# A change to a kernel

A Trainium2 kernel in raw Bass. Each change is traced through the code before it is run; then its result is given, and at the end why.

## The inputs

From the reference program:

~~~python
kernel_name = 'mk_gnn_resnorm_d2_gnn_r8_756aa2'
~~~

The reference program's inputs, by name, type and shape:

~~~text
x: float32 [12500, 256]
src: int32 [212500]
dst: int32 [212500]
edge_attr_4: float32 [212500, 4]
edge_attr_8: float32 [212500, 8]
node_vec1: float32 [12500, 1]
L0_gnn_sc_w0: float32 [64, 64]
L0_gnn_sc_w1: float32 [64, 64]
L0_gnn_lin1_w0: float32 [64, 64]
L0_gnn_lin1_w1: float32 [64, 64]
L0_gnn_fc_w1: float32 [8, 64]
L0_gnn_fc_w2: float32 [64, 256]
L0_gnn_lin2_w00: float32 [64, 64]
L0_gnn_lin2_w01: float32 [64, 64]
L0_gnn_lin2_w10: float32 [64, 64]
L0_gnn_lin2_w11: float32 [64, 64]
L1_gnn_lin_w: float32 [256, 256]
L1_gnn_att: float32 [8, 64]
L1_gnn_ln_w: float32 [256]
L1_gnn_ln_b: float32 [256]
~~~

## The kernel

This version passes the check below. Parts that the changes do not touch are left out, as marked.

~~~python
import math
from contextlib import ExitStack
import concourse.bass as bass
from concourse import mybir
from concourse.alu_op_type import AluOpType as ALU
F32 = mybir.dt.float32
I32 = mybir.dt.int32
ACT = mybir.ActivationFunctionType
AX = mybir.AxisListType.X
P = 128
NODES = 12500
EDGES = 212500
FEAT = 256
MUL = 64
# ... lines 15 to 20 left out
NODES_PAD = NODE_TILES * P
TILES = 14
HALF = TILES // 2
GROUP = TILES * P
GROUPS = 2 * math.ceil(EDGES / GROUP / 2)
EDGES_PAD = GROUPS * GROUP
PER_ROW = EDGES_PAD // P
WINDOW = 128
TABLE = NODES_PAD + WINDOW
# ... lines 30 to 33 left out
TURN = 4
SUB_TURN = 3
RUN = 3
SUB = RUN * P
ROWS = 32
GROUP_SUBS = 4
SUB_TILES = GROUP_SUBS * RUN
SUB_GROUPS = math.ceil(EDGES / (GROUP_SUBS * SUB))
SUBS = SUB_GROUPS * GROUP_SUBS
SUM_WIDE = 10 * MUL
SUB_META = 6 * GROUP_SUBS * RUN
WIN_ROWS = (SUB_GROUPS + 2) * P
ATT_GROUPS = math.ceil(EDGES / GROUP)
# ... lines 47 to 74 left out
def wait_alone(eng, sem, value):
    eng.wait_ge(sem, value)
    eng.nop(nofuse=True)
class Phase:
    def __init__(self, nc, name, kept=None):
        self.nc, self.name, self.stack, self.sems, self.kept = nc, name, ExitStack(), [], kept
# ... lines 81 to 87 left out
    def sb(self, name, shape, dt=F32):
        return self.stack.enter_context(self.nc.sbuf_tensor(f"{self.name}_{name}", shape, dt))
    def ps(self, name, shape, dt=F32):
        return self.stack.enter_context(self.nc.psum_tensor(f"{self.name}_{name}", shape, dt))
    def sem(self, name):
        owner = self if self.kept is None else self.kept
        s = owner.stack.enter_context(self.nc.semaphore(f"{self.name}_{name}"))
        owner.sems.append(s)
        return s
# ... lines 97 to 99 left out
        first = 0
# ... lines 101 to 372 left out
def convolve_edges(nc, io, c, y, sums):
    with Phase(nc, "conv") as ph:
# ... lines 375 to 382 left out
        sel = ph.sb("sel", [P, 2, TILES, WINDOW])
# ... lines 384 to 412 left out
        with Phase(nc, "conv_r") as rs:
# ... lines 414 to 421 left out
            def one_round():
                place()
                with nc.Block() as block:
# ... lines 425 to 517 left out
                    def _(act):
# ... lines 519 to 533 left out
                        def pair(i, first, last):
                            if first:
                                silu(0, 0, True)
                            for b in range(2):
                                g = 2 * i + b
                                for k in range(TILES):
# ... lines 540 to 545 left out
                                    nc.scalar.activation(mids[:, s, 0:4], raw[:, s, 0:4], ACT.Copy,
                                                         scale=ea[:, b, 4 * k:4 * k + 1]).then_inc(ad_done, 1)
# ... lines 548 to 622 left out
def convolve_in_order(nc, io, c, y, sums, kept):
    PAIRS = SUB_TILES // 2
# ... lines 625 to 627 left out
    with Phase(nc, "sub", kept) as ph:
# ... lines 629 to 637 left out
        sel = ph.sb("sel", [P, SUB_TURN, SUB_TILES, 4, ROWS])
        mids = ph.sb("mids", [P, DEPTH, 8, MUL])
        agg_s = ph.sb("agg_s", [P, SUB_TURN, GROUP_SUBS, 4 * MUL])
        row_no = ph.sb("row_no", [P, 1])
# ... lines 642 to 653 left out
        numbered, stepped, set_up = ph.sem("numbered"), ph.sem("stepped"), ph.sem("set_up")
        cleared, cleared_es = ph.sem("cleared"), ph.sem("cleared_es")
        meta_in = [ph.sem(f"meta_in{b}") for b in range(SUB_TURN)]
        rows_in = [[ph.sem(f"rows_in{b}_{u}") for u in range(PAIRS)] for b in range(SUB_TURN)]
        h_done, silu_done, w_done = ph.sem("h_done"), ph.sem("silu_done"), ph.sem("w_done")
        rel_done, sel_done, mids_done = ph.sem("rel_done"), ph.sem("sel_done"), ph.sem("mids_done")
# ... lines 660 to 662 left out
        def has(i, b, d):
            return type(i) is not int or 0 <= SUB_TURN * i + b + d < SUB_GROUPS
        with nc.Block(no_gpsimd_drain=True) as block:
# ... lines 666 to 735 left out
            def _(pe):
# ... lines 737 to 755 left out
                def add_up(g, b, i, k):
# ... lines 757 to 766 left out
                    for m in (1, 2, 3, 0):
                        w, of = (4 * MUL, x[:, 0:4]) if m == 0 else (2 * MUL, x[:, 3 + m::4 - m])
# ... lines 769 to 787 left out
                def turn(i):
# ... lines 789 to 796 left out
                    for b in range(SUB_TURN):
# ... lines 798 to 800 left out
                        more = has(i, b, 1)
                        after, after_i = (b + 1) % SUB_TURN, i + (b + 1) // SUB_TURN
# ... lines 803 to 843 left out
            def _(dve):
# ... lines 845 to 912 left out
                def turn(i):
# ... lines 914 to 918 left out
                    for b in range(SUB_TURN):
# ... lines 920 to 922 left out
                        more = has(i, b, 1)
                        after, after_i = (b + 1) % SUB_TURN, i + (b + 1) // SUB_TURN
# ... lines 925 to 934 left out
def end_convolution(nc, io, c, sums, x1, xpa, att, chunks, kept=None):
    loads = 3 if chunks == 4 else 2
    OUT_AT = 5
    TURN = OUT_AT + 1
    TURNED = 4
    PAIR = 2 * BATCH
    with Phase(nc, f"mid{chunks}", kept) as ph:
# ... lines 942 to 964 left out
        psum_s = [ph.ps(f"s{b}", [P, TURNED, P]) for b in range(2)]
# ... lines 966 to 970 left out
        rows_in = [[ph.sem(f"rows_in{b}_{j}") for j in range(BATCH if chunks == 5 else 0)] for b in range(2)]
# ... lines 972 to 1036 left out
        with nc.Block(no_gpsimd_drain=chunks == 5) as block:
# ... lines 1038 to 1103 left out
                                mm = nc.tensor.transpose(psum_s[n % 2][:, q], parts[q], c["ident"][:])
# ... lines 1105 to 1150 left out
            def _(act):
                def pair(i, first, last):
                    def step(t, n, exists):
# ... lines 1154 to 1158 left out
                        if exists(4):
                            b, j = place_of(n - 4)
                            act.wait_ge(aggr_done, t - 3)
                            nc.scalar.activation(std[:, b, j:j + 1], mean_var[:, b, j, 1:2], ACT.Sqrt,
                                                 bias=c["ln_eps"][:]).then_inc(std_done, 1)
# ... lines 1164 to 1243 left out
def source_maxima(nc, io, c, att, scores):
    with Phase(nc, "maxima") as ph:
        src = ph.sb("src", [P, PER_ROW], I32)
        dst = ph.sb("dst", [P, PER_ROW], I32)
# ... lines 1248 to 1269 left out
        rows_in = [[ph.sem(f"rows_in{b}_{k}") for k in range(TILES)] for b in range(2)]
        idx_done, unpacked, vec, turned = ph.sem("idx_done"), ph.sem("unpacked"), ph.sem("vec"), ph.sem("turned")
# ... lines 1272 to 1276 left out
        with nc.Block() as block:
# ... lines 1278 to 1307 left out
            def _(dve):
# ... lines 1309 to 1321 left out
                def pair(i, first, last):
# ... lines 1323 to 1326 left out
                    for b in range(2):
                        g = 2 * i + b
                        for k in range(TILES):
                            dve.wait_ge(rows_in[b][k], 16 * (i + 1))
# ... lines 1331 to 1343 left out
                for n, (of, marks, back) in enumerate(((own, starts, False), (best, ends, True))):
# ... lines 1345 to 1349 left out
                    nc.vector.tensor_copy(broken8[:], broken[:].to_broadcast([P, HEADS])).then_inc(carried, 1)
                    dve.wait_ge(turned, 2 * n + 1)
# ... lines 1352 to 1358 left out
                    dve.wait_ge(turned, 2 * n + 2)
# ... lines 1360 to 1373 left out
            def _(pe):
                for n in range(2):
                    pe.wait_ge(carried, 2 * n + 1)
                    nc.tensor.transpose(psum_t[0:HEADS, 0:P], tail[:], c["ident"][:])
                    nc.tensor.transpose(psum_b[0:HEADS, 0:P], broken8[:], c["ident"][:]).then_inc(turned, 1)
                    pe.wait_ge(carried, 2 * n + 2)
                    nc.tensor.transpose(psum_c[:, 0:HEADS], carry_t[:], c["ident"][0:HEADS, 0:HEADS])\
                        .then_inc(turned, 1)
def attend_edges(nc, io, c, xpa, att, scores, sums):
    with Phase(nc, "att") as ph:
# ... lines 1384 to 1389 left out
        sel = ph.sb("sel", [P, 2, TILES, WINDOW])
        sel_t = ph.sb("sel_t", [WINDOW, TILES, P])
# ... lines 1392 to 1394 left out
        psum_s = ph.ps("s", [WINDOW, 4, 4, P])
        psum_i = ph.ps("i", [P, 512])
        psum_a = [ph.ps(f"a{b}", [P, 512]) for b in range(2)]
        meta_in = [ph.sem(f"meta_in{b}") for b in range(2)]
        rows_in = [[ph.sem(f"rows_in{b}_{k}") for k in range(TILES)] for b in range(2)]
        rel_done, sel_done, turned = ph.sem("rel_done"), ph.sem("sel_done"), ph.sem("turned")
        turned_copied, ai_done = ph.sem("turned_copied"), ph.sem("ai_done")
# ... lines 1402 to 1405 left out
        def one_round():
            place()
            with nc.Block() as block:
                @block.sync
                def _(sp):
                    def pair(i, first, last):
                        for b in range(2):
                            g = 2 * i + b
                            if not first:
                                wait_alone(sp, msg_done, TILES * (g - 1))
                                wait_alone(sp, ai_done, g - 1)
                            sp.dma_start(ids[:, b], io["ids"][bass.ds(g, 1)].rearrange("o p k -> (o p) k"))\
                                .then_inc(meta_in[b], 16)
                            sp.dma_start(sc[:, b], scores[bass.ds(g * GROUP, GROUP), :]
                                         .rearrange("(p k) (m h) -> p k m h", p=P, m=2)).then_inc(meta_in[b], 16)
                            at = sp.value_load(c["start_i"][0:1, bass.ds(g, 1)], min_val=0, max_val=NODES_PAD)
                            sp.dma_start(ai[:, b], att[bass.ds(at, WINDOW), HEADS:2 * HEADS]).then_inc(meta_in[b], 16)
                    in_pairs(sp, GROUPS, pair)
                @block.gpsimd
                def _(pool):
# ... lines 1426 to 1432 left out
                    def pair(i, first, last):
                        for b in range(2):
                            g = 2 * i + b
                            wait_alone(pool, meta_in[b], 48 * (i + 1))
                            for k in range(TILES):
                                if not first:
                                    wait_alone(pool, agg_done, TILES * (g - 2) + k + 1)
                                nc.gpsimd.indirect_dma_start(xg[:, b, k], None, xpa,
                                                             bass.IndirectOffsetOnAxis(ids[:, b, k:k + 1], 0))\
                                    .then_inc(rows_in[b][k], 16)
# ... lines 1443 to 1449 left out
                    for b in range(2):
                        for k in range(TILES):
                            pool.wait_ge(rows_in[b][k], 16 * GROUPS // 2)
                @block.tensor
                def _(pe):
                    def turn(g, b, first):
                        wait_alone(pe, sel_done, g + 1)
                        if not first:
                            wait_alone(pe, turned_copied, g)
                        for k in range(TILES):
                            last_mm = nc.tensor.transpose(psum_s[:, k // 4, k % 4], sel[:, b, k], c["ident"][:])
                        last_mm.then_inc(turned, 1)
                    def spread(g, b, i, first):
                        pe.wait_ge(turned_copied, g + 1)
                        pe.wait_ge(meta_in[b], 48 * (i + 1))
                        if not first:
                            pe.wait_ge(raw_done, g)
                        for k in range(TILES):
                            last_mm = nc.tensor.matmul(psum_i[:, k * HEADS:(k + 1) * HEADS], sel_t[:, k], ai[:, b],
                                                       start=True, stop=True, skip_group_check=True)
                        last_mm.then_inc(ai_done, 1)
# ... lines 1471 to 1489 left out
                def _(act):
                    def turn_out(g, first):
                        act.wait_ge(turned, g + 1)
                        if not first:
                            act.wait_ge(ai_done, g)
                        for q in range(math.ceil(TILES / 4)):
                            size = min(4, TILES - 4 * q)
                            last = nc.scalar.activation(sel_t[:, 4 * q:4 * q + size], psum_s[:, q, 0:size], ACT.Copy)
                        last.then_inc(turned_copied, 1)
                    def exponent(g, b, i, first):
                        act.wait_ge(below_done, g + 1)
                        for k in range(TILES):
                            act.wait_ge(rows_in[b][k], 16 * (i + 1))
# ... lines 1503 to 1505 left out
                    def copy_out(g, b, first):
# ... lines 1507 to 1509 left out
                        nc.scalar.activation(agg_s[:, b], psum_a[b][:, 0:FEAT + HEADS], ACT.Copy).then_inc(copied, 1)
# ... lines 1511 to 1525 left out
                def _(dve):
                    def select(g, b, i, first):
                        dve.wait_ge(meta_in[b], 48 * (i + 1))
                        nc.vector.tensor_scalar(rel[:], ids[:, b, TILES:2 * TILES], c["start_b"][:, bass.ds(g, 1)],
                                                None, ALU.subtract).then_inc(rel_done, 1)
                        dve.wait_ge(rel_done, g + 1)
                        if not first:
                            dve.wait_ge(agg_done, TILES * (g - 1))
                        nc.vector.tensor_tensor(sel[:, b], rel[:].unsqueeze(2).to_broadcast([P, TILES, WINDOW]),
                                                c["ramp"][:].unsqueeze(1).to_broadcast([P, TILES, WINDOW]),
                                                ALU.is_equal).then_inc(sel_done, 1)
                    def logits(g, b, first):
                        dve.wait_ge(ai_done, g + 1)
# ... lines 1539 to 1543 left out
                        flat = "p k m h -> p (k m h)"
# ... lines 1545 to 1550 left out
                        nc.vector.tensor_tensor(below[:], leaky[:, :, 0], leaky[:, :, 1],
                                                ALU.subtract).then_inc(below_done, 1)
                    def pair(i, first, last):
# ... lines 1554 to 1556 left out
                        for b in range(2):
                            g = 2 * i + b
                            last_g = last and b == 1
                            for k in range(TILES):
                                if k == 0:
                                    dve.wait_ge(prob_done, g + 1)
                                dve.wait_ge(rows_in[b][k], 16 * (i + 1))
                                x = xg[:, b, k, 0:FEAT].rearrange("p (h d) -> p h d", h=HEADS)
                                nc.vector.tensor_tensor(
                                    x, x, xg[:, b, k, FEAT:].unsqueeze(2).to_broadcast([P, HEADS, HEAD_DIM]),
# ... lines 1567 to 1571 left out
                    in_pairs(dve, GROUPS, pair)
            ph.clear()
        rounds(nc, c, one_round)
# ... lines 1575 to 1595 stand in the diff
        first_row = ph.sb("first_row", [1, P])
        change = ph.sb("change", [P, 2, TILES])
        any_change = ph.sb("any_change", [P, 2])
# ... lines 1599 to 1623 left out
        rstd = ph.sb("rstd", [P, 2])
        pre = ph.sb("pre", [P, 2, FEAT])
        bias = ph.sb("bias", [P, 1])
# ... lines 1627 to 1632 stand in the diff
        psum_prob = ph.ps("prob", [P, 512])
        psum_own = ph.ps("dve", [P, 512])
        psum_a = [ph.ps(f"a{b}", [P, 512]) for b in range(2)]
        meta_in = [ph.sem(f"meta_in{b}") for b in range(TURN)]
# ... lines 1637 to 1644 stand in the diff
        best_done, ahead_done, own_carried = ph.sem("best_done"), ph.sem("ahead_done"), ph.sem("own_carried")
        raw_done, leaky_done, below_done, prob_done = (ph.sem(n) for n in ("raw", "leaky", "below", "prob_done"))
        handed, drop_part, drop_done = (ph.sem(n) for n in ("handed", "drop_part", "drop_done"))
# ... lines 1648 to 1659 left out
        ramp = psum_own[:, 0:WINDOW]
        marks = psum_own[:, WINDOW:WINDOW + 2 * HEADS * LINE].rearrange("p (d h k) -> p d h k", d=2, h=HEADS)
        mine = psum_i[:, 0:TILES * HEADS].rearrange("p (k h) -> p k h", k=TILES)
        prob = psum_prob[:, 0:TILES * HEADS].rearrange("p (k h) -> p k h", k=TILES)
        def has(i, b, d):
            return type(i) is not int or 0 <= TURN * i + b + d < ATT_GROUPS
        with nc.Block(no_gpsimd_drain=True) as block:
            @block.sync
            def _(sp):
                def start_of(g):
                    return sp.value_load(c["start_i"][0:1, bass.ds(g, 1)], min_val=0, max_val=NODES_PAD)
                def load(g, b, first):
# ... lines 1672 to 1679 stand in the diff
                def load_x(g, b, first):
                    if not first:
                        wait_alone(sp, pre_done, g - 1)
                    at = start_of(g)
                    sp.dma_start(x_rows[:, b % 2], x1[bass.ds(at, WINDOW), :]).then_inc(x_in[b % 2], 16)
                def store(g, b, first):
# ... lines 1686 to 1689 left out
                    sp.dma_start(out_dram[bass.ds(at, WINDOW), :], res[:, b % 2]).then_inc(stored, 16)
                def weights():
# ... lines 1692 to 1694 left out
                    sp.dma_start(x1[NODES_PAD:TABLE, :], zeros[:, 0:FEAT]).then_inc(cleared, 16)
                def turn(i):
# ... lines 1697 to 1708 left out
                    if type(i) is int and i > 1:
                        for g in range(TURN * i, ATT_GROUPS + 2):
                            if g < ATT_GROUPS:
                                load_x(g, g % TURN, False)
                            store(g - 2, (g - 2) % TURN, False)
                        sp.wait_ge(stored, 16 * ATT_GROUPS)
                in_turns(sp, ATT_GROUPS, TURN, turn, 2)
            @block.gpsimd
            def _(pool):
                nc.gpsimd.iota(row_no[:], [[0, 1]], base=0, channel_multiplier=1,
                               allow_small_or_imprecise_dtypes=True).then_inc(numbered, 1)
                def turn(i):
                    for b in range(TURN):
# ... lines 1722 to 1731 stand in the diff
                in_turns(pool, ATT_GROUPS, TURN, turn)
                for b in range(TURN):
# ... lines 1734 to 1743 stand in the diff
                        last_mm = nc.tensor.matmul(psum_i[:, k * HEADS:(k + 1) * HEADS], sel_t[:, k], ai[:, b],
                                                   start=True, stop=True, skip_group_check=True)
                    if half == 1:
                        last_mm.then_inc(ai_done, 1)
                def turn_ends(g, first):
# ... lines 1749 to 1752 left out
                    for d, of in enumerate((ahead[:, :, TILES], back[:, :, 1])):
                        nc.tensor.transpose(psum_m[0:HEADS, 2 * d], of, c["ident"][:])
                        last_mm = nc.tensor.transpose(psum_m[0:HEADS, 2 * d + 1], broken[:, d], c["ident"][:])
                    last_mm.then_inc(ends_turned, 1)
                def spread_chains(g, b):
                    wait_alone(pe, chained, g + 1)
                    for d, of in enumerate((chain_f[:, b % 2, 0:P], chain_b[:, 1:P + 1])):
                        last_mm = nc.tensor.transpose(spread_carries[:, d * HEADS:(d + 1) * HEADS], of,
                                                      c["ident"][0:HEADS, 0:HEADS])
                    last_mm.then_inc(carries, 1)
                def hand_on(g, b, second):
# ... lines 1764 to 1767 left out
                    nc.tensor.matmul(psum_hand[:, 0:WIDE], hand_col[:, b:b + 1], agg_s[:, (b - 1) % 2],
                                     start=True, stop=True, skip_group_check=True)
                    nc.tensor.matmul(psum_hand[:, WIDE:WIDE + HEADS], c["ident"][:, P - 1:P],
# ... lines 1771 to 1778 stand in the diff
                    mm = nc.tensor.matmul(psum_a[b % 2][:, 0:WIDE], sel[:, b, k], xg[:, b, k], start=(k == 0),
                                     stop=(k == TILES - 1 and not has(i, b, -1)), skip_group_check=True)
                    if k % 2 == 1:
                        mm.then_inc(agg_done, 2)
                def turn(i):
                    if type(i) is int and i == 0:
# ... lines 1785 to 1790 stand in the diff
                        spread(0, 0, 0, 1, True)
                    for b in range(TURN):
                        g = TURN * i + b
                        if not has(i, b, 0):
                            break
                        more = has(i, b, 1)
                        after, after_i = (b + 1) % TURN, i + (b + 1) // TURN
                        for k in range(TILES):
                            if k == 2 and has(i, b, -1):
# ... lines 1800 to 1805 stand in the diff
                                spread(g + 1, after, after_i, 0, False)
                                spread(g + 1, after, after_i, 1, False)
                            if is_pair(i, 0) and b == 1 and k == 0:
# ... lines 1809 to 1817 left out
                            pe.wait_ge(agg_done, TILES)
                            pe.nop().then_inc(summed, 1)
                in_turns(pe, ATT_GROUPS, TURN, turn)
            @block.scalar
            def _(act):
                def take_own(g, b, i, first):
                    act.wait_ge(rows_in[b], 16 * TILES * (i + 1))
                    if not first:
# ... lines 1826 to 1840 stand in the diff
                        act.wait_ge(msg_done, TILES * g)
                    nc.scalar.activation(xg[:, b, :, FEAT:], below[:], ACT.Exp)
                    nc.scalar.activation(prob, below[:], ACT.Exp).then_inc(prob_done, 1)
                def copy_out(g, b):
                    act.wait_ge(summed, g + 1)
                    nc.scalar.activation(agg_s[:, b % 2], psum_a[b % 2][:, 0:WIDE], ACT.Copy).then_inc(copied, 1)
                def root(ready):
                    act.wait_ge(var_done, ready)
                    nc.scalar.activation(std[:], mean_var[:, :, 1], ACT.Sqrt, bias=c["ln_eps"][:]).then_inc(std_done, 1)
                def powers(g, b):
                    act.wait_ge(normed, g + 1)
                    nc.scalar.activation(low[:], psum_a[b % 2][:, 0:FEAT], ACT.Relu, scale=-1.0, bias=below_one[:])\
                        .then_inc(low_done, 1)
                    act.wait_ge(low_done, g + 1)
                    nc.scalar.activation(power[:], low[:], ACT.Exp, scale=-1.0).then_inc(power_done, 1)
                def results(g, b, free):
                    act.wait_ge(bias_done, g + 2)
                    if not free:
                        act.wait_ge(stored, 16 * (g - 1))
                    nc.scalar.activation(res[:, b % 2], pre[:, b % 2], ACT.Identity, scale=rstd[:, 1:2],
# ... lines 1861 to 1870 stand in the diff
                        if not has(i, b, 0):
                            break
                        more = has(i, b, 1)
                        after, after_i = (b + 1) % TURN, i + (b + 1) // TURN
                        if has(i, b, -1):
# ... lines 1876 to 1882 stand in the diff
                            root(2 * g - 1)
                            powers(g - 1, (b - 1) % TURN)
                            if has(i, b, -2):
                                results(g - 2, (b - 2) % TURN, not has(i, b, -4))
                        if more:
                            exponent(g + 1, after, False)
                    if type(i) is int and i > 0:
                        g, b = ATT_GROUPS - 1, (ATT_GROUPS - 1) % TURN
# ... lines 1891 to 1898 left out
            def _(dve):
                nc.vector.memset(psum_own[:], NEG).then_inc(set_up, 1)
                nc.vector.memset(own[:], NEG).then_inc(set_up, 1)
                nc.vector.memset(hand[:], 0.0).then_inc(set_up, 1)
                nc.vector.memset(chain_b[:], NEG).then_inc(set_up, 1)
                nc.vector.memset(chain_f[:], NEG).then_inc(set_up, 1)
                nc.vector.tensor_copy(first_row[:], c["ident"][0:1, :]).then_inc(set_up, 1)
                nc.vector.memset(below_one[:], -1.0).then_inc(set_up, 1)
                nc.vector.memset(mean_var[:], 1.0).then_inc(set_up, 1)
                nc.vector.memset(zeros[:], 0.0).then_inc(zeroed, 1)
                dve.wait_ge(set_up, 8)
                nc.vector.tensor_copy(ramp, c["ramp"][:]).then_inc(set_up, 1)
                nc.vector.tensor_tensor(step_f[:, 1:], c["start_b"][:, 1:], c["start_b"][:, 0:GROUPS - 1],
                                        ALU.subtract).then_inc(stepped, 1)
                dve.wait_ge(stepped, 1)
# ... lines 1914 to 1924 stand in the diff
                    nc.vector.tensor_scalar(ln_b[:], psum_a[1][:, FEAT:2 * FEAT], -1.0, None, ALU.add)\
# ... lines 1926 to 1932 stand in the diff
                                            None, ALU.subtract).then_inc(rel_done, 1)
                    dve.wait_ge(rel_done, g + 1)
                    if not first:
                        dve.wait_ge(agg_done, TILES * (g - TURN + 1))
                    nc.vector.tensor_tensor(sel[:, b], rel[:].unsqueeze(2).to_broadcast([P, TILES, WINDOW]),
# ... lines 1938 to 1944 stand in the diff
                    nc.vector.memset(own[:, :, 0], NEG)
                    dve.wait_ge(changes, g + 1)
                    nc.vector.tensor_reduce(any_change[:], change[:], AX, ALU.max).then_inc(broke, 1)
                    for d in range(2):
                        nc.vector.tensor_scalar(marks[:, d, :, 1:TILES + 1],
                                                change[:, d:d + 1].to_broadcast([P, HEADS, TILES]), NEG, None,
                                                ALU.mult)
                    nc.vector.tensor_copy(hand_col[:, b:b + 1], hand[:, bass.ds(g, 1)])
                    dve.wait_ge(broke, g + 1)
                    nc.vector.tensor_scalar(broken[:], any_change[:].unsqueeze(2).to_broadcast([P, 2, HEADS]), NEG,
                                            None, ALU.mult).then_inc(prepared, 1)
                def scan(to, of, d, initial=NEG):
# ... lines 1957 to 1989 left out
                def logits(g, b, first):
                    dve.wait_ge(ai_done, g + 1)
# ... lines 1992 to 1997 left out
                    flat = "p k m h -> p (k m h)"
# ... lines 1999 to 2034 left out
                def centre(g, b):
                    nc.vector.scalar_tensor_tensor(out=rows_of(b), in0=rows_of(b), scalar=mean_var[:, 0, 0:1],
                                                   in1=ln_w[:], op0=ALU.subtract, op1=ALU.mult).then_inc(centred, 1)
# ... lines 2038 to 2055 left out
                def fall(g, b):
                    dve.wait_ge(handed, g)
                    nc.vector.tensor_tensor(drop[:], psum_hand[:, WIDE:WIDE + HEADS], tops[0:1, b, 0],
                                            ALU.subtract).then_inc(drop_part, 1)
# ... lines 2060 to 2077 left out
                def turn(i):
# ... lines 2079 to 2087 left out
                    for b in range(TURN):
# ... lines 2089 to 2091 left out
                        more = has(i, b, 1)
                        after, after_i = (b + 1) % TURN, i + (b + 1) // TURN
# ... lines 2094 to 2150 left out
def end_attention(nc, io, c, heads, x1, out_dram):
    with Phase(nc, "end") as ph:
# ... lines 2153 to 2168 left out
        bias = ph.sb("bias", [P, 2, BATCH])
        psum_ln = ph.ps("ln", [P, 512])
        ln_in, one_set, ln_spread, ln_made = ph.sem("ln_in"), ph.sem("one_set"), ph.sem("ln_spread"), ph.sem("ln_made")
        rows_in = [ph.sem(f"rows_in{b}") for b in range(2)]
# ... lines 2173 to 2179 left out
        flat = "p j f -> p (j f)"
        with nc.Block() as block:
            @block.sync
            def _(sp):
                sp.dma_start(ln_row[:, 0:FEAT], io["ln_w"].rearrange("(o f) -> o f", o=1)).then_inc(ln_in, 16)
                sp.dma_start(ln_row[:, FEAT:], io["ln_b"].rearrange("(o f) -> o f", o=1)).then_inc(ln_in, 16)
                def load(s, b):
                    sp.dma_start(rows[:, b].rearrange(flat), batch_rows(heads, s)).then_inc(rows_in[b], 16)
                    sp.dma_start(xn[:, b].rearrange(flat), batch_rows(x1, s)).then_inc(x_in[b], 16)
                def store(s, b):
                    wait_alone(sp, out_done, s + 1)
                    sp.dma_start(batch_rows(out_dram, s), res[:, b].rearrange(flat)).then_inc(stored[b], 16)
# ... lines 2192 to 2219 left out
            def _(act):
# ... lines 2221 to 2224 left out
                def norm(to, of, n, sem):
                    for j in range(BATCH):
                        nc.scalar.activation(to[:, j], of[:, j], ACT.Identity, scale=rstd[:, n, j:j + 1],
                                             bias=bias[:, n, j:j + 1]).then_inc(sem, 1)
                def pair(i, first, last):
                    for b in range(2):
# ... lines 2231 to 2240 left out
                        for j in range(BATCH):
                            a = nc.scalar.activation(res[:, b, j], pre[:, j], ACT.Identity,
                                                     scale=rstd[:, 1, j:j + 1], bias=bias[:, 1, j:j + 1])
# ... lines 2244 to 2246 left out
            def _(dve):
# ... lines 2248 to 2262 left out
                def pair(i, first, last):
                    for b in range(2):
                        s = 2 * i + b
                        dve.wait_ge(rows_in[b], 16 * (i + 1))
# ... lines 2267 to 2302 left out
def gnn(nc, io, out):
# ... lines 2304 to 2307 left out
    sub_sums = scratch("sub_sum_rows", [WIN_ROWS, SUM_WIDE])
    heads = scratch("head_rows", [TABLE, FEAT + HEADS])
    x1 = scratch("x1_rows", [TABLE, FEAT])
    xpa = scratch("xpa_rows", [NODES_PAD, FEAT + HEADS])
    att = scratch("att_rows", [TABLE, 2 * HEADS])
    scores = scratch("score_rows", [EDGES_PAD, 2 * HEADS])
    with ExitStack() as ctx:
        def keep(name, shape, dt=F32):
            return ctx.enter_context(nc.sbuf_tensor(name, shape, dt))
        c = {
# ... lines 2318 to 2328 left out
            "node_row": keep("node_row", [P, NODE_TILES], I32),
# ... lines 2330 to 2332 left out
            "start_i": keep("start_i", [1, GROUPS], I32), "start_b": keep("start_b", [P, GROUPS]),
        }
        project_sources(nc, io, c, y, att)
        fit = nc.values_load(c["fit"][0:1, 0:1], min_val=0, max_val=4 * NODES_PAD)
        with nc.If(fit < WINDOW):
            nc.all_engine_barrier()
            with Phase(nc, "fit") as kept:
                convolve_in_order(nc, io, c, y, sub_sums, kept)
                end_convolution(nc, io, c, sub_sums, x1, xpa, att, 5, kept)
                attend_in_order(nc, io, c, xpa, att, x1, out, kept)
        with nc.Else():
            nc.all_engine_barrier()
            clear_tables(nc, [sums, heads])
            start_windows(nc, c, "start1")
            convolve_edges(nc, io, c, y, sums)
            end_convolution(nc, io, c, sums, x1, xpa, att, 4)
            start_windows(nc, c, "start2")
            source_maxima(nc, io, c, att, scores)
            attend_edges(nc, io, c, xpa, att, scores, heads)
            end_attention(nc, io, c, heads, x1, out)
def laid_out(inputs):
    import numpy as np
    a = {k: np.ascontiguousarray(v) for k, v in inputs.items()}
# ... lines 2356 to 2364 left out
    src, dst = edges(a["src"], 0), edges(a["dst"], NODES)
    dst_before = np.concatenate([np.full(1, -1, dst.dtype), dst[:-1]])
    dst_after = np.concatenate([dst[1:], np.full(1, -1, dst.dtype)])
    grouped = (GROUPS, P, TILES)
# ... lines 2369 to 2377 left out
    scalars = edges(a["edge_attr_8"], 0).reshape(GROUPS, P, 2, HALF, SCALARS).transpose(2, 4, 0, 3, 1)
    return {
        "x": x, "x_t": np.ascontiguousarray(x[:, order].reshape(BATCHES, P, BATCH, FEAT).transpose(3, 0, 2, 1))
        .reshape(FEAT, NODES_PAD),
        "node_factor": np.ascontiguousarray(factor.reshape(BATCHES, P, BATCH).transpose(1, 0, 2))
        .reshape(P, NODE_TILES),
        "first_dst": np.ascontiguousarray(dst[::GROUP]), "last_dst": np.ascontiguousarray(dst[GROUP - 1::GROUP]),
        "sub_first": np.ascontiguousarray(sub_dst[:, 0]), "sub_last": np.ascontiguousarray(sub_dst[:, -1]),
        "sub_meta": np.ascontiguousarray(np.concatenate([
            by_partition(a["src"], 0), by_partition(a["dst"], NODES),
            np.ascontiguousarray(by_partition(a["edge_attr_4"], 0)).view(np.int32)], axis=2)),
# ... lines 2389 to 2395 stand in the diff
        "edge_attr": np.ascontiguousarray(edges(a["edge_attr_4"], 0).reshape(GROUPS, P, TILES * 4)),
        "edge_scalars_t": np.ascontiguousarray(scalars).reshape(2 * SCALARS, EDGES_PAD // 2),
        "sc_w0": a["L0_gnn_sc_w0"], "sc_w1": a["L0_gnn_sc_w1"],
# ... lines 2399 to 2402 left out
        "lin_w": a["L1_gnn_lin_w"], "lin_w_t": np.ascontiguousarray(a["L1_gnn_lin_w"].T),
        "att_t": np.ascontiguousarray(a["L1_gnn_att"].T),
        "ln_w": a["L1_gnn_ln_w"], "ln_b": a["L1_gnn_ln_b"],
    }
def kernel(**inputs):
# ... lines 2408 to 2411 left out
    io = {name[3:-5]: nc.dram_tensor(name, v.shape, mybir.dt.from_np(v.dtype), kind="ExternalInput").ap()
# ... lines 2413 to 2417 left out
~~~

## The check

Each version is built for the chip and then run in the instruction-level simulator with its race detector on. The run must end, and the outputs must be finite and agree with the reference within bounds. A version can fail by a data race, a semaphore race, a deadlock, NaN or inf, wrong values, a read of memory that it has not written, or a refusal by the build. The simulator fills memory that was never written with NaN and refuses most reads of bytes that still belong to an earlier tile.

## Change 1, to the kernel above

~~~diff
--- before.py
+++ after.py
@@ -1575,21 +1575,20 @@
 def attend_in_order(nc, io, c, xpa, att, x1, out_dram, kept):
     LINE = TILES + 2
     WIDE = FEAT + HEADS
+    QUARTS = math.ceil(TILES / 4)
+    FLIGHT = 4
     PARTS = ((0, 4), (4, 8), (8, 11), (11, 14))
     with Phase(nc, "ord", kept) as ph:
         meta = ph.sb("meta", [P, TURN, 4 * TILES], I32)
         ids = meta[:, :, 0:2 * TILES]
         near = meta[:, :, 2 * TILES:].rearrange("p b (d k) -> p b d k", d=2)
         ai = ph.sb("ai", [WINDOW, TURN, HEADS])
-        targets = ph.sb("targets", [WINDOW, TURN, TILES * P], I32)
         xg = ph.sb("xg", [P, TURN, TILES, WIDE])
         agg_s = ph.sb("agg_s", [P, 2, WIDE])
         rel = ph.sb("rel", [P, TILES])
         sel = ph.sb("sel", [P, TURN, TILES, WINDOW])
         sel_t = ph.sb("sel_t", [WINDOW, TILES, P])
         row_no = ph.sb("row_no", [P, 1])
-        below_row = ph.sb("below_row", [P, GROUPS])
-        one = ph.sb("one", [P, 1])
         step_f = ph.sb("step_f", [P, GROUPS])
         hand = ph.sb("hand", [P, GROUPS])
         hand_col = ph.sb("hand_col", [P, TURN])
@@ -1627,6 +1626,7 @@
         low = ph.sb("low", [P, FEAT])
         power = ph.sb("power", [P, FEAT])
         res = ph.sb("res", [P, 2, FEAT])
+        psum_s = ph.ps("s", [WINDOW, 4, P])
         psum_i = ph.ps("i", [P, 512])
         psum_m = ph.ps("m", [P, 4, P])
         psum_hand = ph.ps("hand_row", [1, 512])
@@ -1637,8 +1637,8 @@
         rows_in = [ph.sem(f"rows_in{b}") for b in range(TURN)]
         zeroed, cleared = ph.sem("zeroed"), ph.sem("cleared")
         numbered, stepped, set_up = ph.sem("numbered"), ph.sem("stepped"), ph.sem("set_up")
-        rel_done, sel_done, apart = ph.sem("rel_done"), ph.sem("sel_done"), ph.sem("apart")
-        sel_t_done, ai_done, lowered = ph.sem("sel_t_done"), ph.sem("ai_done"), ph.sem("lowered")
+        rel_done, sel_done, turned = ph.sem("rel_done"), ph.sem("sel_done"), ph.sem("turned")
+        turned_copied, ai_done = ph.sem("turned_copied"), ph.sem("ai_done")
         changes, broke, prepared = ph.sem("changes"), ph.sem("broke"), ph.sem("prepared")
         own_done, ends_done, ends_turned = ph.sem("own_done"), ph.sem("ends_done"), ph.sem("ends_turned")
         started, chained, carries = ph.sem("started"), ph.sem("chained"), ph.sem("carries")
@@ -1672,8 +1672,6 @@
                     if not first:
                         wait_alone(sp, below_done, g - TURN + 1)
                     sp.dma_start(meta[:, b], io["att_meta"][bass.ds(g, 1)].rearrange("o p k -> (o p) k"))\
-                        .then_inc(meta_in[b], 16)
-                    sp.dma_start(targets[:, b], io["targets"][bass.ds(g, 1), :].to_broadcast([WINDOW, TILES * P]))\
                         .then_inc(meta_in[b], 16)
                     at = start_of(g)
                     sp.dma_start(ai[:, b], att[bass.ds(at, WINDOW), HEADS:2 * HEADS]).then_inc(meta_in[b], 16)
@@ -1722,10 +1720,14 @@
                         g = TURN * i + b
                         if not has(i, b, 0):
                             break
-                        wait_alone(pool, meta_in[b], 48 * (i + 1))
+                        wait_alone(pool, meta_in[b], 32 * (i + 1))
                         for k in range(TILES):
                             if k % 2 == 0 and has(i, b, -TURN):
                                 wait_alone(pool, agg_done, TILES * (g - TURN) + k + 2)
+                            if k % 2 == 1 and (k >= FLIGHT or has(i, b, -1)):
+                                of, turns = (b, i) if k >= FLIGHT else ((b - 1) % TURN, i + (b - 1) // TURN)
+                                landed = k - FLIGHT + 1 + (0 if k >= FLIGHT else TILES)
+                                wait_alone(pool, rows_in[of], 16 * (TILES * turns + landed))
                             nc.gpsimd.indirect_dma_start(xg[:, b, k], None, xpa,
                                                          bass.IndirectOffsetOnAxis(ids[:, b, k:k + 1], 0))\
                                 .then_inc(rows_in[b], 16)
@@ -1734,10 +1736,18 @@
                     pool.wait_ge(rows_in[b], 16 * TILES * len(range(b, ATT_GROUPS, TURN)))
             @block.tensor
             def _(pe):
+                def turn_over(g, b, q, first):
+                    if q == 0:
+                        wait_alone(pe, sel_done, g + 1)
+                    if not (first and q == 0):
+                        wait_alone(pe, turned_copied, QUARTS * g + q)
+                    for k in range(4 * q, min(TILES, 4 * q + 4)):
+                        last_mm = nc.tensor.transpose(psum_s[:, k % 4], sel[:, b, k], c["ident"][:])
+                    last_mm.then_inc(turned, 1)
                 def spread(g, b, i, half, first):
+                    pe.wait_ge(turned_copied, QUARTS * g + 2 * half + 2)
                     if half == 0:
-                        pe.wait_ge(sel_t_done, g + 1)
-                        pe.wait_ge(meta_in[b], 48 * (i + 1))
+                        pe.wait_ge(meta_in[b], 32 * (i + 1))
                         if not first:
                             pe.wait_ge(raw_done, g)
                     for k in range(half * HALF, (half + 1) * HALF):
@@ -1771,8 +1781,6 @@
                                      tops[:, (b - 1) % TURN, 1], start=True, stop=True,
                                      skip_group_check=True).then_inc(handed, 1)
                 def add_up(g, b, i, k):
-                    if k == 0:
-                        pe.wait_ge(sel_done, g + 1)
                     for k0, k1 in PARTS:
                         if k == k0:
                             pe.wait_ge(msg_done, TILES * g + k1)
@@ -1785,6 +1793,8 @@
                         pe.wait_ge(ln_in, 32)
                         nc.tensor.matmul(psum_a[1][:], c["one_row"][:], ln_row[:], start=True, stop=True)\
                             .then_inc(ln_spread, 1)
+                        for q in range(QUARTS):
+                            turn_over(0, 0, q, True)
                         turn_ends(0, True)
                         spread(0, 0, 0, 0, True)
                         spread_chains(0, 0)
@@ -1800,6 +1810,8 @@
                                 hand_on(g, b, not has(i, b, -2))
                             if k == 2 and more:
                                 turn_ends(g + 1, False)
+                            if k in (0, 3, 4, 6) and more:
+                                turn_over(g + 1, after, (0, 3, 4, 6).index(k), False)
                             if k == 7 and more:
                                 spread_chains(g + 1, after)
                             if k == 8 and more:
@@ -1826,15 +1838,13 @@
                         act.wait_ge(best_done, g)
                     nc.scalar.activation(own[:, :, 1:TILES + 1], xg[:, b, :, FEAT:].rearrange("p k h -> p h k"),
                                          ACT.Copy).then_inc(own_done, 1)
-                def select_t(g, b, i, first):
-                    act.wait_ge(meta_in[b], 48 * (i + 1))
-                    if not first:
+                def turn_out(g, q, first):
+                    act.wait_ge(turned, QUARTS * g + q + 1)
+                    if q == 0 and not first:
                         act.wait_ge(ai_done, g)
-                    flat = sel_t[:].rearrange("w k p -> w (k p)")
-                    nc.scalar.activation(flat, targets[:, b], ACT.Abs, bias=below_row[:, bass.ds(g, 1)])\
-                        .then_inc(apart, 1)
-                    act.wait_ge(apart, g + 1)
-                    nc.scalar.activation(flat, flat, ACT.Relu, scale=-1.0, bias=one[:]).then_inc(sel_t_done, 1)
+                    size = min(4, TILES - 4 * q)
+                    nc.scalar.activation(sel_t[:, 4 * q:4 * q + size], psum_s[:, 0:size], ACT.Copy)\
+                        .then_inc(turned_copied, 1)
                 def exponent(g, b, first):
                     act.wait_ge(below_done, g + 1)
                     if not first:
@@ -1861,10 +1871,10 @@
                                          bias=bias[:]).then_inc(res_done, 1)
                 def turn(i):
                     if type(i) is int and i == 0:
-                        act.wait_ge(set_up, 11)
-                        act.wait_ge(lowered, 2)
+                        act.wait_ge(set_up, 2)
                         take_own(0, 0, 0, True)
-                        select_t(0, 0, 0, True)
+                        for q in range(QUARTS):
+                            turn_out(0, q, True)
                         exponent(0, 0, True)
                     for b in range(TURN):
                         g = TURN * i + b
@@ -1876,7 +1886,8 @@
                             copy_out(g - 1, (b - 1) % TURN)
                         if more:
                             take_own(g + 1, after, after_i, False)
-                            select_t(g + 1, after, after_i, False)
+                            for q in range(QUARTS):
+                                turn_out(g + 1, q, False)
                         if has(i, b, -1):
                             act.wait_ge(drop_done, g)
                             nc.scalar.activation(shrink[:], drop[:], ACT.Exp).then_inc(shrunk, 1)
@@ -1914,11 +1925,7 @@
                 dve.wait_ge(numbered, 1)
                 nc.vector.tensor_scalar(hand[:, 1:], step_f[:, 1:], row_no[:], None, ALU.is_equal)\
                     .then_inc(set_up, 1)
-                nc.vector.memset(one[:], 1.0).then_inc(set_up, 1)
-                nc.vector.tensor_scalar(below_row[:], c["start_b"][:], -1.0, None, ALU.mult).then_inc(lowered, 1)
-                dve.wait_ge(lowered, 1)
-                nc.vector.tensor_scalar(below_row[:], below_row[:], row_no[:], None, ALU.subtract).then_inc(lowered, 1)
-                dve.wait_ge(set_up, 11)
+                dve.wait_ge(set_up, 10)
                 def norm_weights():
                     dve.wait_ge(ln_spread, 1)
                     nc.vector.tensor_copy(ln_w[:], psum_a[1][:, 0:FEAT]).then_inc(ln_made, 1)
@@ -1926,7 +1933,7 @@
                         .then_inc(ln_made, 1)
                     dve.wait_ge(ln_made, 2)
                 def select(g, b, i, first):
-                    dve.wait_ge(meta_in[b], 48 * (i + 1))
+                    dve.wait_ge(meta_in[b], 32 * (i + 1))
                     if not is_pair(g, 0):
                         dve.wait_ge(sel_done, g)
                     nc.vector.tensor_scalar(rel[:], ids[:, b, TILES:2 * TILES], c["start_b"][:, bass.ds(g, 1)],
@@ -1938,7 +1945,7 @@
                                             ramp.unsqueeze(1).to_broadcast([P, TILES, WINDOW]),
                                             ALU.is_equal).then_inc(sel_done, 1)
                 def prepare(g, b, i):
-                    dve.wait_ge(meta_in[b], 48 * (i + 1))
+                    dve.wait_ge(meta_in[b], 32 * (i + 1))
                     nc.vector.tensor_tensor(
                         change[:], ids[:, b, TILES:2 * TILES].unsqueeze(1).to_broadcast([P, 2, TILES]), near[:, b],
                         ALU.not_equal).then_inc(changes, 1)
@@ -2389,7 +2396,6 @@
         "sub_scalars_t": sub_scalars,
         "src": src, "dst": dst, "dst_before": dst_before, "dst_after": dst_after,
         "ids": np.ascontiguousarray(np.concatenate([src.reshape(grouped), dst.reshape(grouped)], axis=2)),
-        "targets": np.ascontiguousarray(dst.reshape(grouped).swapaxes(1, 2)).reshape(GROUPS, GROUP),
         "near": np.ascontiguousarray(np.concatenate([dst_before.reshape(grouped), dst_after.reshape(grouped)], axis=2)),
         "att_meta": np.ascontiguousarray(np.concatenate([v.reshape(grouped) for v in (src, dst, dst_before, dst_after)],
                                                         axis=2)),
~~~

### Trace

1. The hunks in order.
- Allocations: `targets`, `below_row` and `one` go; `QUARTS` = 4 and `FLIGHT` = 4 come; `psum_s` is new.
- Semaphores: `apart`, `sel_t_done` and `lowered` go; `turned` and `turned_copied` come.
- Sync: the `targets` load goes, so `meta_in[b]` gets 32 per turn.
- Pool: waits on 32, and new waits on `rows_in` at odd `k`.
- PE: `turn_over` is new, `spread` waits on `turned_copied`, and `add_up` loses its `sel_done` wait.
- ACT: `turn_out` replaces `select_t`, and `set_up` is awaited at 2.
- DVE: three set-up instructions go, `set_up` is awaited at 10, and the `meta_in` counts change.
- Host: the `targets` array goes.

2. Space. `psum_s` is [128, 4, 128] fp32, which is 2048 bytes per partition, one bank. The printed PSUM tiles are `psum_s`, `psum_i`, `psum_m`, `psum_hand`, `psum_prob`, `psum_own` and two of `psum_a`. That makes 8 banks of 8. `spread_carries` is bound in unprinted lines, but the run of `ph.ps` lines is printed whole. SBUF shrinks by 4·1792·4 = 28672 bytes for `targets` alone.

3. Set-up counts. DVE increments `set_up` eight times up to `mean_var`, then for `ramp` (9) and `hand` (10). The eleventh was `one`, now gone, so `dve.wait_ge(set_up, 10)` is reachable. ACT's 2 covers the memsets of `psum_own` and `own`. Does ACT lose cover for `below_one` or `mean_var`? `powers` waits on `normed` and `root` on `var_done`, both raised by DVE after its own wait for 10. Closed.

4. `meta_in`. `load` now issues two DMAs, `meta` and `ai`, each adding 16. Pool, `spread`, `select` and `prepare` all wait for 32·(i+1), the full total of the turn. No printed 48 survives in this phase.

5. `turn_over` against `turn_out`.
- Group 0: q=0 waits for `sel_done` 1; q=1, 2, 3 wait for `turned_copied` 1, 2, 3. ACT waits for `turned` 1, 2, 3, 4.
- Group 1: q=0 waits for `turned_copied` 4, then 5, 6, 7. ACT waits for 5 to 8.
- Each refill of the single bank follows the copy that empties it, so PE writes and ACT reads do not meet there.
- Sizes are 4, 4, 4 and 2; tiles 12 and 13 land in slots 0 and 1, and `psum_s[:, 0:size]` reads only those.

6. Values and overwrites of `sel_t`. `spread` half 0 reads tiles 0..6 and waits for 4g+2 copies, covering tiles 0..7. Half 1 reads 7..13 and waits for 4g+4. Overwriting by the next group waits in `turn_out` at q=0 for `ai_done` g, raised by the last matmul of half 1. The transpose of `sel` holds the 0/1 mask with windows on partitions, as `sel_t` needs. Operands are fp32 throughout, SBUF to PSUM on PE and PSUM to SBUF on ACT.

7. `add_up` without `sel_done`. PE already awaited `sel_done` g+1 in `turn_over` q=0 for that group, earlier on its queue. Reuse of `sel[:, b]` by DVE waits for `agg_done` of the slot's former group; those matmuls stand after its transposes on PE, and the Trainium skill states that matmuls complete in program order. Closed.

8. Can PE and ACT lock? In group g, PE runs `turn_over(g+1)` at k = 0, 3, 4, 6. ACT runs `take_own(g+1)`, then four `turn_out`, and only then the shrink, `root`, `powers` and `exponent(g+1)`. `exponent(g)` was issued one step earlier, so for their exponentials the messages of g do not need this step's ACT tail. `turn_ends(g+1)` at k=2 needs data that begins with `take_own(g+1)`, ahead of the `turn_out` calls. The printed part shows no cycle. DVE's turn order is left out, so whether it awaits `shrunk` or `power_done` before tile 8's message is not decided here.

9. Pool's throttle: `wait_alone(pool, rows_in[of], 16 * (TILES * turns + landed))`.
- Group 0: k=5 waits on `rows_in[0]` for 16·2 = 32, after k=0..4 were issued. Then k=7 for 64, k=9 for 96, k=11 for 128 and k=13 for 160.
- Group 1: k=1 has `of`=0, landed = 1−4+1+14 = 12, value 192; k=3 waits for 224.
- Group 4 (i=1, b=0): k=1 has `of`=3, turns=0, value 192; k=5 waits on `rows_in[0]` for 16·16 = 256.
- Every value is reachable from gathers already issued, so the wait itself does not hang.

10. What may meet those waits? Before the change, `rows_in[b]` was awaited only at the total 16·14·(i+1), which needs every gather. Now at k=5 five gathers are in flight on one semaphore, with 80 increments possible, and the wait is for 32. The Trainium skill's DMA page says a gather's increments come from engines finishing independently, and that with two DMAs in flight on one semaphore a later one's early completions can fill an earlier one's count. So 32 may consist of gathers 0 and 1, or of partial counts from all five.

11. Does something else order the five? Each `indirect_dma_start` increments the same `rows_in[b]`, and no wait stands between k=0 and k=4 in group 0. The `agg_done` wait at even `k` needs `has(i, b, -TURN)`, which is false there. Sharing Pool's queue gives no ordering of completions, by the same skill page. Other phases give gathers one semaphore per tile, such as `rows_in[b][k]`.

12. Is data harmed? The partial wait guards no buffer: tile k's own slot is guarded by `agg_done`, and ACT still awaits the full total in `take_own`. Values stay right. The fault is in the semaphore's meaning only: a wait that different increments can meet. It would be harmless only if the detector treated one queue's increments as ordered.

13. Forecast. Values, banks and the transpose handshake close. The partial-count waits on `rows_in` are ambiguous from the first group on every schedule, met at k=5. A deadlock through the hidden DVE order is only possible. A semaphore race is the likeliest first failure, with a pass if the detector takes one queue's increments as ordered.

Verdict before the run: it fails with a semaphore race (chance of passing: 42 in 100).

### Result

The version failed with a semaphore race.

~~~text
SemaphoreRace: Pool (I-7676) waits for semaphore $218 ord_rows_in0 >= 32, which can be met by Pool (I-7662) (incremented it to 16), Pool (I-7665) (incremented it to 32) and also by Pool (I-7671) (incremented it to 64), Pool (I-7674) (incremented it to 80): on hardware the wait may pass after either.
~~~

## Trying a fix

Step 10 found this. At k=5 Pool waits for 32 on ord_rows_in0 with gathers k=0..4 unordered in flight; the message names four of them, at 16, 32, 64 and 80. Each throttle wait must count every gather already issued on its semaphore.

~~~diff
--- before.py
+++ after.py
@@ -1725,7 +1725,7 @@
                             if k % 2 == 0 and has(i, b, -TURN):
                                 wait_alone(pool, agg_done, TILES * (g - TURN) + k + 2)
-                            if k % 2 == 1 and (k >= FLIGHT or has(i, b, -1)):
-                                of, turns = (b, i) if k >= FLIGHT else ((b - 1) % TURN, i + (b - 1) // TURN)
-                                landed = k - FLIGHT + 1 + (0 if k >= FLIGHT else TILES)
+                            if k % FLIGHT == 0 and (k > 0 or has(i, b, -1)):
+                                of, turns = (b, i) if k > 0 else ((b - 1) % TURN, i + (b - 1) // TURN)
+                                landed = k if k > 0 else TILES
                                 wait_alone(pool, rows_in[of], 16 * (TILES * turns + landed))
                             nc.gpsimd.indirect_dma_start(xg[:, b, k], None, xpa,
~~~

Waits now stand at k=4, 8 and 12 for 16·(14·i+k), and at k=0 for the former group's full 16·14·(turns+1). Every increment issued so far is counted, and later ones follow the wait on Pool. At most four gathers are in flight and no semaphore is added. The gathers awaited are already issued, so no cycle arises from them. The left-out DVE order may still hide a second fault. Chance of passing: 77 in 100.

The patched version passed the check.

The pass confirms that full counts at k=0, 4, 8 and 12 remove the ambiguity with the semaphores unchanged; the patched version was not run on a chip. The patch cures the fault and lets at most four gathers be in flight. It gives up overlap at those four points, since Pool first waits until all the gathers it issued have landed. The failing version let up to five be in flight even where its counts were met as meant.

## Why change 1 failed

The deciding rule is in the message and in the Trainium skill's DMA page: the engines that carry a DMA finish independently, so the increments of later gathers on one semaphore can fill the count meant for earlier ones. Before the change, the printed waits on `rows_in[b]` were only for totals that needed every gather issued on it so far.

On a chip the wait could pass early, but no printed line takes data on it: `take_own` waited for the full `16 * TILES * (i + 1)`. Only the limit on gathers in flight would loosen; what that limit protects is not printed, not run.

The trace in hindsight. The forecast was right, and steps 9 to 11 decided it. One statement is too wide: step 11's "Other phases give gathers one semaphore per tile" holds for `rows_in[b][k]` in `attend_edges`, but `convolve_in_order` makes `PAIRS = SUB_TILES // 2`, that is 6 for 12 tiles. The result settles the doubt in steps 12 and 13: increments from one queue's gathers are not taken as ordered. Step 8 rested on left-out DVE lines; the patched version leaves that handshake as it is and ran to the end, which answers the deadlock doubt for it in the simulator only.

To carry over. When a change adds a wait on a semaphore that several DMAs in flight increment, check that every increment the awaited value does not count is ordered after the wait, or after the increments that it does count. A DMA that is ordered after neither can fill the count. A batch that is awaited while such DMAs are in flight needs its own semaphore; on a shared one, the wait can instead count all that was issued on it, with the next DMA issued after the wait, as the patch does.
